# A change to a kernel

A Trainium2 kernel in raw Bass. Each change is traced through the code before it is run; then its result is given, and at the end why.

## The inputs

The reference program's inputs, by name, type and shape:

~~~text
x: float32 [3125, 256]
src: int32 [53125]
dst: int32 [53125]
edge_weight: float32 [53125]
L0_gnn_W0: float32 [128, 256]
L0_gnn_b0: float32 [128]
L0_gnn_W1: float32 [128, 128]
L0_gnn_b1: float32 [128]
L0_mix_wq: float32 [256, 256]
L0_mix_wk: float32 [256, 256]
L0_mix_wv: float32 [256, 256]
L0_mix_wo: float32 [256, 256]
L0_mix_bo: float32 [256]
L0_mix_ln_k_g: float32 [64]
L0_mix_ln_k_b: float32 [64]
L0_mix_ln_v_g: float32 [64]
L0_mix_ln_v_b: float32 [64]
L0_ffn_gate_w: float32 [256, 8]
L0_ffn_gate_b: float32 [8]
L0_ffn_w1: float32 [8, 256, 1024]
L0_ffn_b1: float32 [8, 1024]
L0_ffn_w2: float32 [8, 1024, 256]
L0_ffn_b2: float32 [8, 256]
~~~

## The kernel

This version passes the check below. Parts that the changes do not touch are left out, as marked.

~~~python
from contextlib import ExitStack, contextmanager
import concourse.bass as bass
from concourse import mybir
from concourse.alu_op_type import AluOpType as ALU
F32 = mybir.dt.float32
BF16 = mybir.dt.bfloat16
F16 = mybir.dt.float16
I32 = mybir.dt.int32
ACT = mybir.ActivationFunctionType
AX_X = mybir.AxisListType.X
ds = bass.ds
N = 3125
E = 53125
D = 256
H = 128
P = 128
NT = 25
NE = 8
# ... lines 19 to 23 left out
F = 1024
NH = 8
HD = 64
FMAX = 3.4028234663852886e38
LAST = N - (NT - 1) * P
NP = NT * P
NR = NT + 1
# ... lines 31 to 33 left out
ET = E // EP
WC = 18
C2 = WC // 2
WIN = P * WC
SW = NR * WC
GROUPS = ((0, 2), (2, 6), (6, 11), (11, 16), (16, 21), (21, 25))
KT = 5
OWN = 1024.0
# ... lines 42 to 49 stand in the diff
UNITS += [[(j, NT - 1) for j in range(i, min(i + 4, NT))] for i in range(0, NT, 4)]
NU = len(UNITS)
NC = 32
LEAD = NT
ROOT_SEED = float(0x5F3759DF)
Z1 = STRIPS[:NS - 2] + [[20, 21], [22, 23], [24]]
NZ = len(Z1)
GATES = Z1[:NZ - 2] + [[22, 23, 24]]
# ... lines 58 to 73 left out
HOT_IT, BUILD_IT, APPLY_IT = 2, 3, 4
# ... lines 75 to 83 left out
def graph_program(nc, a, out):
    ctx = ExitStack()
    with ctx:
        def sb(name, shape, dt=F32):
            return ctx.enter_context(nc.sbuf_tensor(name, shape, dt))
        def sem(name):
            return ctx.enter_context(nc.semaphore(name))
# ... lines 91 to 95 left out
        XX = sb("XX", [P, NT, ROW])
        XN, X1 = XX[:, :, 0:D], XX[:, :, D:2 * D]
# ... lines 98 to 101 left out
        RING = sb("RING", [P, 5, 2560])
# ... lines 103 to 105 left out
        ring = RING[:, :, :].rearrange("p s n -> p (s n)")
# ... lines 107 to 113 left out
        iota_s = hb[:, 3375:3609].bitcast(BF16)
        fresh = hb[:, 3609:3843].bitcast(BF16)
# ... lines 116 to 119 left out
        wq_n = hb[:, 5376:5888].rearrange("p (r n) -> p r n", r=2)
        woT = hb[:, 5888:6400].rearrange("p (r n) -> p r n", r=2)
# ... lines 122 to 139 left out
        zts = [W[:, 2048 + 512 * i:2560 + 512 * i] for i in range(2)]
        tbuf = [W[:, 3072 + 512 * i:3584 + 512 * i].rearrange("p (t n) -> p t n", n=H) for i in range(2)]
        wk_n = ring[:, 0:512].rearrange("p (r n) -> p r n", r=2)
        wv_n = ring[:, 512:1024].rearrange("p (r n) -> p r n", r=2)
        wo_n = ring[:, 1024:1536].rearrange("p (r n) -> p r n", r=2)
        W0_n = ring[:, 1536:1792]
        W1_n = ring[:, 1792:1920]
# ... lines 147 to 152 stand in the diff
        e_dst = xtf[0:EP, 0:ET].bitcast(I32)
        e_src = xtf[0:EP, ET:2 * ET].bitcast(I32)
        e_val = xtf[0:EP, 2 * ET:3 * ET]
        e_dstf = xtf[0:EP, 3 * ET:4 * ET]
        e_srcf = xtf[0:EP, 4 * ET:5 * ET]
        e_dot = xtf[0:EP, 2176:2176 + P]
        e_iota = xtf[:, 3200:6400]
        e_row = ring[0:EP, 0:NP]
        e_tile = ring[:, NP:2 * NP]
        e_int = ring[:, 2 * NP:3 * NP].bitcast(I32)
        e_chunk = ring[:, 3 * NP:3 * NP + 2560]
        w1s = [xtf[:, 0:2048].rearrange("p (c f) -> p c f", c=2), ring[:, 0:2048].rearrange("p (c f) -> p c f", c=2)]
        w2s = [xtf[:, 2048:4096].rearrange("p (c f) -> p c f", c=8), ring[:, 2048:4096].rearrange("p (c f) -> p c f", c=8)]
        xtb = [xtf[:, 4096 + 1024 * i:5120 + 1024 * i].rearrange("p (t n) -> p t n", n=D) for i in range(2)]
        xbT = ring[:, 4096:6144].rearrange("p (s c f) -> p s c f", s=2, c=2)
        b2_b = ring[:, 6144:6144 + NE * D]
        xbs = ring[:, 8192:8192 + 8 * ROW].rearrange("p (s c f) -> p s c f", s=2, c=4)
# ... lines 170 to 173 left out
        iota_n = sb("iota_n", [P, P])
        iota_k = sb("iota_k", [P, 2 * P], F16)
# ... lines 176 to 178 left out
        ident = sb("ident", [P, P])
        ident_b = sb("ident_b", [P, P], BF16)
        own_b = sb("own_b", [P, P], BF16)
        before = sb("before", [P, P], BF16)
# ... lines 183 to 186 left out
        wkvT = sb("wkvT", [P, 2, 512])
        W0T = sb("W0T", [P, 2, H])
        W1T = sb("W1T", [P, H])
        b1T = sb("b1T", [P, F // P, NE])
        gate_w = sb("gate_w", [P, 2, NE])
        gate_b = sb("gate_b", [P, NE])
        bo_b = sb("bo_b", [P, D])
# ... lines 194 to 200 stand in the diff
        kvc = sb("kvc", [P, 2])
        blank = W[:, 2048:2048 + ROW]
        M = W[:, 3364:3876].rearrange("p (c n) -> p c n", c=2)
        nmx = sb("nmx", [P, 2, 4])
        rsum = sb("rsum", [P, 2, 4])
        rrec = sb("rrec", [P, 2, 4])
        gate = wkvT[:, :, :].rearrange("p c n -> p (c n)")
# ... lines 208 to 222 left out
        bst = sb("bst", [P, NT, 6])
        lnm = sb("lnm", [P, NT])
        lnr = sb("lnr", [P, NT])
        lna = sb("lna", [P, NT])
        lnb = sb("lnb", [P, NT])
        ps = ctx.enter_context(nc.psum_tensor("ps", [P, 8, 512], F32))
# ... lines 229 to 231 left out
        RANK = 5
        MISC = 6
        PROD = 7
        HNB = 5
        MIXB = 6
        TURN = (2, 7)
        XTB = 3
# ... lines 239 to 245 stand in the diff
        s_constv = sem("s_constv")
        s_cnt0 = sem("s_cnt0")
        s_tot0 = sem("s_tot0")
        s_base = sem("s_base")
        s_win = [sem(f"s_win{g}") for g in range(len(GROUPS))]
        s_dve = sem("s_dve")
        s_scan = sem("s_scan")
# ... lines 253 to 274 left out
        s_mrd = sem("s_mrd")
        s_bo = sem("s_bo")
        s_xn = sem("s_xn")
        s_stats = sem("s_stats")
        s_var = sem("s_var")
        s_root = sem("s_root")
        s_rstd = sem("s_rstd")
# ... lines 282 to 288 stand in the diff
        s_prod = sem("s_prod")
        s_sq = sem("s_sq")
        s_hvar = sem("s_hvar")
        s_hroot = sem("s_hroot")
        s_khat = sem("s_khat")
        s_kvt = sem("s_kvt")
        s_vsum = sem("s_vsum")
# ... lines 296 to 359 left out
        @block.sync
        def _(sp):
            flat = lambda name: a[name].rearrange("(p t) -> p t", t=ET)
            sp.dma_start(dflat, flat("dst")).then_inc(s_dst, 16)
            sp.wait_ge(s_base, 1)
            for g, (t0, t1) in enumerate(GROUPS):
                with sp.Fori(t0, t1) as j:
# ... lines 367 to 372 stand in the diff
                for to, cols in ((xbuf_dram, blank[:, 0:D]), (rbuf_dram, blank[:, D:ROW])):
                    w = D if to is xbuf_dram else RES
                    sp.dma_start(to[i * XS:(i + 1) * XS, :].rearrange("(p c) d -> p c d", p=P), cols.unsqueeze(1).to_broadcast([P, XS // P, w])).then_inc(s_xz, 16)
            sp.wait_ge(s_rounds, 1)
            with more_rounds(sp):
                sp.wait_ge(s_mixp, NT)
                sp.wait_ge(s_app, NU)
# ... lines 380 to 384 left out
                sp.dma_start(e_src, flat("src")).then_inc(m_load, 16)
                sp.dma_start(e_val, flat("edge_weight")).then_inc(m_load, 16)
                wide = adj_dram[0:30].rearrange("(k c) p n -> k c p n", c=5)
                def put(c, jj, last):
# ... lines 389 to 392 left out
                    to = adj_dram[31, :, jj * P:(jj + 1) * P] if last else adj_dram[30][:, ds(c * 5 * P + jj * P, P)]
                    sp.dma_start(to, e_tile[:, 6 * 512:NP]).then_inc(m_store, 16)
# ... lines 395 to 418 left out
            def before(t0, t1):
                last = min(t1, NT - 1)
                sp.dma_start(out[t0 * P:last * P, :].rearrange("(t p) d -> p t d", p=P), X1[:, t0:last, :]).then_inc(s_pre, 16)
                if t1 == NT:
                    sp.dma_start(out[last * P:N, :], X1[0:LAST, last, :]).then_inc(s_pre, 16)
# ... lines 424 to 463 left out
        def _(gp):
            gp.iota(ints[:, 0:NT], pattern=[[P, NT]], base=0, channel_multiplier=0).then_inc(s_const, 1)
            gp.memset(ones_f[:, :], 1.0).then_inc(s_const, 1)
            gp.memset(X1[:, NT - 1, :], 0.0).then_inc(s_zero, 1)
            gp.iota(ids, pattern=[[P, NT]], base=0, channel_multiplier=1).then_inc(s_zero, 1)
            gp.iota(ints[:, 32:32 + P], pattern=[[1, P]], base=0, channel_multiplier=0).then_inc(s_const, 1)
            gp.iota(ints[:, 160:160 + 2 * P], pattern=[[1, P], [0, 2]], base=1 + int(OWN), channel_multiplier=0).then_inc(s_const, 1)
            gp.iota(ints[:, 416:416 + SW], pattern=[[1, NR], [0, WC]], base=0, channel_multiplier=0).then_inc(s_const, 1)
            gp.iota(ints[:, 900:900 + SW], pattern=[[0, NR], [1, WC]], base=0, channel_multiplier=0).then_inc(s_const, 1)
            gp.iota(ints[:, 1400:1400 + 2 * NR], pattern=[[1, NR], [0, 2]], base=0, channel_multiplier=0).then_inc(s_const, 1)
            gp.wait_ge(s_const, 2)
            gp.affine_select(out=before_f, in_=ones_f[:, :], compare_op=ALU.is_gt, fill=0.0,
                             base=0, pattern=[[1, P]], channel_multiplier=-1).then_inc(s_const, 1)
            gp.affine_select(out=ident[:, :], in_=ones_f[:, :], compare_op=ALU.is_equal, fill=0.0,
# ... lines 478 to 483 stand in the diff
                    j = it - 1
                    w1, w2, w3 = (recs[:, f, j * NR:(j + 1) * NR] for f in (2, 3, 4))
                    gp.wait_ge(s_recrd, j + 1)
                    gp.tensor_tensor(w1, w1, w2, ALU.add).then_inc(s_wpart, 1)
                    gp.wait_ge(s_wpart, j + 1)
# ... lines 489 to 495 stand in the diff
                    gp.wait_ge(s_khat, m + 1)
                    ge(gp, s_vsum, m)
                    gp.tensor_tensor(vacc.rearrange("p (c n) -> p c n", c=2), vacc.rearrange("p (c n) -> p c n", c=2), khat[m % 2][:, 2:4, 0:P], ALU.add).then_inc(s_vsum, 1)
            gp.wait_ge(s_m, 1)
            gp.memset(blank, 0.0).then_inc(s_blank, 1)
            gp.wait_ge(s_blank, 1)
            gp.memset(blank[:, ROW - 1:ROW].bitcast(I32), NOWHERE).then_inc(s_zero, 1)
# ... lines 503 to 509 left out
            def scatter(k):
                gp.wait_ge(s_slot, k + 1)
                gp.wait_ge(s_xn2, k + 1)
                for j in GATES[k]:
                    n = P if j < NT - 1 else LAST
                    gp.indirect_dma_start(xbuf_dram[:, :], bass.IndirectOffsetOnAxis(ap=sidx[0:n, j:j + 1], axis=0),
                                          XX[0:n, j, 0:D], None, bounds_check=NE * XS - 1, oob_is_err=False).then_inc(s_disp, 16)
            def scatter_rest(k):
                gp.wait_ge(s_prob, k + 1)
                for j in GATES[k]:
                    n = P if j < NT - 1 else LAST
# ... lines 521 to 527 left out
            for k in range(NGT - 2, NGT):
                scatter_rest(k)
            gp.wait_ge(s_pre, 16 * 2)
            for e in range(NE):
                for c in range(4):
                    n = min(P, CAPX - c * P)
                    gp.wait_ge(s_row, 4 * e + c + 1)
                    gp.indirect_dma_start(out[:, :], bass.IndirectOffsetOnAxis(ap=xbs[0:n, e % 2, c, 2 * D + 1:ROW].bitcast(I32), axis=0),
# ... lines 536 to 547 stand in the diff
                            (gvb[:, 0, :], a["L0_mix_ln_v_g"].partition_broadcast(P)), (gvb[:, 1, :], a["L0_mix_ln_v_b"].partition_broadcast(P)),
                            (cols[:, 0:1], col("L0_gnn_b0")),
# ... lines 550 to 565 stand in the diff
                nc.scalar.copy(XT[:, :, j * P:(j + 1) * P], ps[:, MISC, D:2 * D].rearrange("p (c n) -> p c n", c=2)).then_inc(s_xt, 1)
            def squares(m):
                g, i = m // KT, m % KT
                act.wait_ge(s_prod, m + 1)
                ge(act, s_khat, m - 5)
                nc.scalar.copy(KC[m % 6], ps[:, PROD, :])
                ge(act, s_sq, m)
                for h in range(NH):
                    head = nc.scalar.activation(sq[:, h * HD:(h + 1) * HD], ps[:, PROD, h * HD:(h + 1) * HD], ACT.Square,
                                                accum_out=hvar[:, g % 2, i * NH + h:i * NH + h + 1])
                head.then_inc(s_sq, 1)
            def kept(j):
                act.wait_ge(s_slotted, j + 1)
                nc.scalar.copy(recs[:, :, j * NR:(j + 1) * NR], ps[:, MISC, 0:5 * NR].rearrange("p (f s) -> p f s", f=5)).then_inc(s_recrd, 1)
# ... lines 580 to 585 left out
            def evac(u):
# ... lines 587 to 592 left out
                nc.scalar.copy(RING[:, n % 2, u % 5 * 512:u % 5 * 512 + w], ps[:, u % 2, 0:w]).then_inc(s_bev, 1)
                if u == last_unit(n):
                    act.wait_ge(s_bev, u + 1)
                    w = 5 * 512 if n < NC - 1 else 5 * P
                    act.dma_start(adj_dram[n, :, 0:w], RING[:, n % 2, 0:w]).then_inc(s_ast[n % 2], 16)
            def strip_out(k):
                w = len(STRIPS[k]) * P
# ... lines 600 to 605 stand in the diff
                if it < NT:
                    turned(it)
                    if it + 3 < NT:
                        normal(it + 3)
                if it in range(KT, NT + 1, KT):
# ... lines 611 to 616 stand in the diff
                if 0 <= u < LEAD:
                    weigh(u)
                if 1 <= it <= NT:
                    kept(it - 1)
                if 0 <= u < NU:
# ... lines 622 to 627 stand in the diff
                act.wait_ge(s_zc, Z_ENDS[l][k])
                ge(act, s_zt[l], k - 1)
                if l == 0:
                    nc.scalar.activation(zts[k % 2][:, 0:w], ps[:, k % 2, 0:w], ACT.Identity, bias=cols[:, 0:1]).then_inc(s_zev[l], 1)
                else:
                    nc.scalar.copy(zts[k % 2][:, 0:w], ps[:, k % 2, 0:w]).then_inc(s_zev[l], 1)
            def ex(l, k):
                act.wait_ge(s_nm[l], k + 1)
                ge(act, s_sm[0] if l == 0 else s_sum[1], k - 1)
                for i in range(len((STRIPS, Z1)[l][k])):
                    src = ps[:, TURN[k % 2], i * P:(i + 1) * P] if l == 0 else ebuf[k % 2][:, i, :]
                    last = nc.scalar.activation(ebuf[k % 2][:, i, :], src, ACT.Exp, bias=nmx[:, k % 2, i:i + 1], accum_out=rsum[:, k % 2, i:i + 1])
# ... lines 640 to 644 left out
            def xtout(k):
# ... lines 646 to 649 left out
                for b in range(i0 // 2, (i0 + n + 1) // 2):
                    w = min(2, i0 + n - 2 * b)
                    last = nc.scalar.copy(xtb[g % 2][:, 2 * b:2 * b + w, :], ps[:, XTB + b, 0:w * D].rearrange("p (t n) -> p t n", n=D))
                last.then_inc(s_xtb, 1)
            def exp8(k):
                t = slice(GATES[k][0], GATES[k][-1] + 1)
# ... lines 656 to 685 left out
            def rows_out(e, s):
                for c in range(2):
                    act.wait_ge(s_xbt, 2 * e + c + 1)
                    nc.scalar.copy(xbT[:, s, c, :], ps[:, c, :]).then_inc(s_xbv, 1)
            def hidden(e):
                for f in range(8):
# ... lines 692 to 694 left out
                    nc.scalar.activation(hmT[:, f, 0:CAPX], ps[:, 2 + f % 3, 0:CAPX], ACT.Relu, bias=b1T[:, f, e:e + 1]).then_inc(s_hidv, 1)
# ... lines 696 to 701 left out
        def _(dve):
            v = nc.vector
            chain = [0]
            def link(ins):
                chain[0] += 1
                ins.then_inc(s_dve, 1)
                dve.wait_ge(s_dve, chain[0])
            def variance(t):
                me, se, mo, so = bst[:, t, 1], bst[:, t, 2], bst[:, t, 4], bst[:, t, 5]
                link(v.tensor_tensor(lnm[:, t], me, mo, ALU.add))
                link(v.tensor_scalar(lnm[:, t], lnm[:, t], 0.5, None, ALU.mult))
                link(v.tensor_tensor(lna[:, t], me, mo, ALU.subtract))
                link(v.scalar_tensor_tensor(out=lna[:, t], in0=lna[:, t], scalar=0.25, in1=lna[:, t], op0=ALU.mult, op1=ALU.mult))
                link(v.tensor_tensor(lnb[:, t], se, so, ALU.add))
                link(v.scalar_tensor_tensor(out=lnb[:, t], in0=lnb[:, t], scalar=1.0 / D, in1=lna[:, t], op0=ALU.mult, op1=ALU.add))
                v.tensor_scalar(lnb[:, t], lnb[:, t], EPS, None, ALU.add).then_inc(s_var, 1)
            def rstd(t, roots):
                dve.wait_ge(s_root, roots)
                link(v.reciprocal(lna[:, t], lnr[:, t]))
                link(v.tensor_tensor(lna[:, t], lna[:, t], lnb[:, t], ALU.mult))
                link(v.tensor_tensor(lnr[:, t], lnr[:, t], lna[:, t], ALU.add))
                link(v.tensor_scalar(lnr[:, t], lnr[:, t], 0.5, None, ALU.mult))
                link(v.reciprocal(lnr[:, t], lnr[:, t]))
# ... lines 725 to 743 stand in the diff
            v.tensor_scalar(own_b[:, :], ident[:, :], OWN, None, ALU.mult)
            v.tensor_scalar(iota_e[:, :], ints[:, 32:32 + NE], 1.0 / NE, None, ALU.mult)
            v.tensor_scalar(last_e[:, :], ints[:, 32:32 + NE], float(XS), float(CAPX - 1), ALU.mult, ALU.add)
            link(v.memset(base_b[:, :], 0.0))
            v.tensor_scalar(base_b[0:1, :], ints[0:1, 32:32 + NE], float(XS), None, ALU.mult)
            v.memset(base_b[32:33, :], -1.0)
            v.tensor_copy(upto_b[:, :], upto[:, :])
# ... lines 751 to 755 left out
            v.engine_nop().then_inc(s_constv, 1)
            dve.wait_ge(s_constv, 1)
            def prepare(g):
                t0, t1 = GROUPS[g]
                n, m = slice(t0 * WC, t1 * WC), slice(0, (t1 - t0) * WC)
                dve.wait_ge(s_win[g], 16 * 3 * (t1 - t0))
                v.tensor_copy(srcf[:, m], src_w[:, n])
                v.tensor_copy(dstf[:, m], dst_w[:, n])
                field = lambda f: pay[:, t0 * C2:t1 * C2, f, :]
# ... lines 765 to 767 left out
                each = lambda x: x[:, t0:t1].unsqueeze(2).to_broadcast([P, t1 - t0, WC])
                v.tensor_scalar(quo[:, m], srcf[:, m], 1.0 / P, 0.5 / P - 0.5, ALU.mult, ALU.add)
                v.tensor_tensor(field(0).rearrange("p (t c) i -> p t c i", c=C2), dstf[:, m].rearrange("p (t c i) -> p t c i", c=C2, i=2),
                                thr[:, t0:t1].unsqueeze(2).unsqueeze(3).to_broadcast([P, t1 - t0, C2, 2]), ALU.subtract)
                link(v.tensor_tensor(pairs(val_w[:, n]), pairs(val_w[:, n]), field(2), ALU.subtract))
                v.tensor_scalar(quo[:, m], quo[:, m], MAGIC, MAGIC, ALU.add, ALU.subtract)
                v.scalar_tensor_tensor(out=pairs(inv[:, m]), in0=field(0), scalar=float(P - 1), in1=field(0), op0=ALU.subtract, op1=ALU.mult)
# ... lines 775 to 777 left out
                link(v.tensor_tensor(field(4), pairs(val_w[:, n]), field(3), ALU.subtract))
# ... lines 779 to 782 left out
            def spread(j):
# ... lines 784 to 787 left out
                link(v.tensor_tensor(ohs[b].rearrange("p (s c) -> p s c", c=WC), iota_s.rearrange("p (s c) -> p s c", c=WC),
                                     g.unsqueeze(1).to_broadcast([P, NR, WC]), ALU.is_equal))
                v.tensor_tensor_scan(out=scan[b], data0=fresh, data1=ohs[b], initial=0.0, op0=ALU.mult, op1=ALU.add).then_inc(s_scan, 1)
                v.tensor_tensor(ohp[b].rearrange("p (c s i) -> p c s i", s=NR, i=2),
                                iota_sp.rearrange("p (s i) -> p s i", i=2).unsqueeze(1).to_broadcast([P, C2, NR, 2]),
                                g.rearrange("p (c i) -> p c i", i=2).unsqueeze(2).to_broadcast([P, C2, NR, 2]), ALU.is_equal)
            def slot(j):
# ... lines 795 to 797 left out
                v.tensor_reduce(rk, ps[:, RANK, 0:SW].rearrange("p (s c) -> p c s", c=WC), AX_X, ALU.max).then_inc(s_ranked, 1)
                dve.wait_ge(s_ranked, j + 1)
                ge(dve, s_slotted, j - 1)
                v.tensor_tensor(ohk[b].rearrange("p (c k i) -> p c k i", k=P, i=2),
                                iota_k[:, :].rearrange("p (k i) -> p k i", i=2).unsqueeze(1).to_broadcast([P, C2, P, 2]),
                                rk.rearrange("p (c i) -> p c i", i=2).unsqueeze(2).to_broadcast([P, C2, P, 2]), ALU.is_equal)
                v.tensor_tensor(V[:, b, :].rearrange("p (c f s i) -> p c f s i", f=5, s=NR, i=2),
                                ohp[b].rearrange("p (c s i) -> p c s i", s=NR, i=2).unsqueeze(2).to_broadcast([P, C2, 5, NR, 2]),
                                pay[:, j * C2:(j + 1) * C2, :, :].unsqueeze(3).to_broadcast([P, C2, 5, NR, 2]),
                                ALU.mult).then_inc(s_pay, 1)
            def head_var(g):
                dve.wait_ge(s_sq, KT * (g + 1))
                v.tensor_scalar(hvar[:, g % 2, :], hvar[:, g % 2, :], 1.0 / HD, EPS, ALU.mult, ALU.add).then_inc(s_hvar, 1)
# ... lines 811 to 818 left out
            def normed(m):
# ... lines 820 to 822 left out
                v.tensor_tensor(khat[m % 2][:, :, 0:P].rearrange("p g (h d) -> p g h d", d=HD), KC[m % 6].rearrange("p (g h d) -> p g h d", g=4, d=HD),
                                hrs[:, g % 2, i * NH:(i + 1) * NH].rearrange("p (g h) -> p g h", g=4).unsqueeze(3).to_broadcast([P, 4, 2, HD]), ALU.mult).then_inc(s_khat, 1)
            def hots(u):
# ... lines 826 to 835 left out
                grid = lambda f: field(f).unsqueeze(2).to_broadcast([P, n, P])
                every = iota_n[:, :].unsqueeze(1).to_broadcast([P, n, P])
                v.tensor_tensor(h[:, 0, 0:n, :], every, grid(0), ALU.is_equal).then_inc(s_eq, 1)
                own = [t for t, g in b if t == g]
                if own:
                    i = own[0] * NR + EXTRA
                    v.tensor_scalar(h[:, 0, 4, :], iota_n[:, :], recs[:, 0, i:i + 1], recs[:, 2, i:i + 1], ALU.is_equal, ALU.mult)
                    v.tensor_scalar(h[:, 1, 4, :], iota_n[:, :], recs[:, 1, i:i + 1], None, ALU.is_equal)
                last = v.tensor_tensor(h[:, 1, 0:n, :], every, grid(1), ALU.is_equal)
                if u >= LEAD:
                    dve.wait_ge(s_eq, u + 1)
                    last = v.tensor_tensor(h[:, 0, 0:n, :], h[:, 0, 0:n, :], grid(2), ALU.mult)
# ... lines 848 to 857 left out
            def mixed(m):
                dve.wait_ge(s_mixp, m + 1)
                dve.wait_ge(s_bo, m + 1)
                v.tensor_tensor(X1[:, m, :], X1[:, m, :], ps[:, MIXB, 0:D], ALU.add).then_inc(s_mrd, 1)
            def kv_tail():
                dve.wait_ge(s_kvt, NT)
                dve.wait_ge(s_vtot, 1)
                for c in range(2):
                    sv = ps[:, PROD, c * P:(c + 1) * P].rearrange("p (h d) -> p h d", d=HD)
                    g_v = gvb[:, 0, :].unsqueeze(1).to_broadcast([P, 2, HD])
                    b_v = gvb[:, 1, :].unsqueeze(1).to_broadcast([P, 2, HD])
                    t = sq[:, 0:P].rearrange("p (h d) -> p h d", d=HD)
                    u = sq[:, P:2 * P].rearrange("p (h d) -> p h d", d=HD)
                    k2 = kvp[:, c, :].rearrange("p (h d) -> p h d", d=HD)
                    link(v.tensor_tensor(k2, ps[:, KVACC, c * (P + 1):c * (P + 1) + P].rearrange("p (h d) -> p h d", d=HD), g_v, ALU.mult))
# ... lines 873 to 875 left out
                    link(v.tensor_scalar(k2, k2, cols[:, 1:2], None, ALU.mult))
                    link(v.tensor_tensor(t, sv, g_v, ALU.mult))
                    link(v.tensor_scalar(u, b_v, float(N), None, ALU.mult))
                    link(v.tensor_tensor(t, t, u, ALU.add))
                    link(v.tensor_scalar(t, t, cols[:, 2:3], None, ALU.mult))
                    link(v.tensor_tensor(k2, k2, t, ALU.add))
                    link(v.tensor_scalar(k2, k2, 1.0 / N, None, ALU.mult))
# ... lines 883 to 905 stand in the diff
                turn = it in range(KT, NT + 1, KT)
                if turn:
                    head_var(it // KT - 1)
                if 1 <= it < NT:
# ... lines 910 to 915 stand in the diff
                    head_scale(it // KT - 1)
                if KV_LAG <= it < NT + KV_LAG:
                    normed(it - KV_LAG)
                u = it - HOT_IT
                if 0 <= u < NU:
                    hots(u)
                if u - 5 in ends[:-1]:
# ... lines 923 to 946 left out
            with more_rounds(dve):
# ... lines 948 to 960 left out
                with dve.Fori(0, NT) as j:
                    with dve.Fori(0, ET) as c:
                        dve.wait_ge(m_mm, j * ET + c + 1)
                        v.tensor_scalar(e_dot, iota_n[0:EP, :], e_dstf[:, ds(c, 1)], e_val[:, ds(c, 1)], ALU.is_equal, ALU.mult)
# ... lines 965 to 967 left out
                    v.tensor_scalar(e_dstf, e_dstf, float(P), None, ALU.subtract).then_inc(m_prep, 1)
# ... lines 969 to 985 left out
            for k in range(NS):
                b, n = k % 2, len(STRIPS[k])
                t = slice(4 * k, 4 * k + n)
                dve.wait_ge(s_zt[0], k + 1)
                v.tensor_reduce(nmx[:, b, 0:n], ps[:, TURN[b], 0:n * P].rearrange("p (t n) -> p t n", n=P), AX_X, ALU.max, negate=True).then_inc(s_nm[0], 1)
                dve.wait_ge(s_ex[0], k + 1)
                link(v.reciprocal(rrec[:, b, 0:n], rsum[:, b, 0:n]))
                v.tensor_tensor(S0[:, t, :], ebuf[b][:, 0:n, :], rrec[:, b, 0:n].unsqueeze(2).to_broadcast([P, n, P]), ALU.mult).then_inc(s_sm[0], 1)
# ... lines 994 to 996 left out
                link(v.tensor_tensor(X1[:, t, 0:H], X1[:, t, 0:H], tbuf[b][:, 0:n, :], ALU.add))
            span = lambda k: slice(Z1[k][0], Z1[k][-1] + 1)
            block_of = lambda k: slice(GATES[k][0], GATES[k][-1] + 1)
            def biased(k):
                b, n = k % 2, len(Z1[k])
                dve.wait_ge(s_zt[1], k + 1)
                link(v.tensor_tensor(ebuf[b][:, 0:n, :], ps[:, TURN[b], 0:n * P].rearrange("p (t n) -> p t n", n=P),
                                     gb1_b[:, :].unsqueeze(1).to_broadcast([P, n, P]), ALU.add))
                v.tensor_reduce(nmx[:, b, 0:n], ebuf[b][:, 0:n, :], AX_X, ALU.max, negate=True).then_inc(s_nm[1], 1)
            def summed(k):
# ... lines 1007 to 1009 left out
                for i, j in enumerate(Z1[k]):
                    last = v.scalar_tensor_tensor(out=tbuf[b][:, i, :], in0=ebuf[b][:, i, :], scalar=rrec[:, b, i:i + 1], in1=HB[:, j, H:D],
                                                  op0=ALU.mult, op1=ALU.add)
                last.then_inc(s_sum[1], 1)
            def finished(k):
                b, n, t = k % 2, len(Z1[k]), span(k)
                dve.wait_ge(s_tanh[1], k + 1)
                v.tensor_tensor(X1[:, t, H:D], X1[:, t, H:D], tbuf[b][:, 0:n, :], ALU.add).then_inc(s_x1, 1)
            def moments(k):
                dve.wait_ge(s_x1, k + 1)
                for j in Z1[k]:
                    last = v.bn_stats(bst[:, j, :], X1[:, j, :])
                link(last)
                for j in Z1[k]:
                    last = v.bn_aggr(mv[:, j, :], bst[:, j, :])
                link(last)
            def root(k):
# ... lines 1027 to 1031 left out
                for _ in range(3):
# ... lines 1033 to 1035 left out
            def chosen(k):
                n, t = len(GATES[k]), block_of(k)
                wide = lambda x: x.unsqueeze(2).to_broadcast([P, n, NE])
                each = lambda x: x.unsqueeze(1).to_broadcast([P, n, NE])
# ... lines 1040 to 1042 left out
                for i, j in enumerate(GATES[k]):
                    last = v.scalar_tensor_tensor(out=tb8[:, j, :], in0=ps[:, LGB, i * NE:(i + 1) * NE], scalar=nr[:, 1, j:j + 1], in1=gate_b[:, :],
# ... lines 1045 to 1047 left out
                link(v.tensor_reduce(best, tb, AX_X, ALU.max))
                v.tensor_tensor(tb, tb, wide(best), ALU.subtract).then_inc(s_tb, 1)
                dve.wait_ge(s_tb, k + 1)
                link(v.scalar_tensor_tensor(out=tc, in0=tb, scalar=0.0, in1=each(iota_e[:, :]), op0=ALU.is_lt, op1=ALU.add))
                link(v.tensor_reduce(eid, tc, AX_X, ALU.min))
                if n > 3:
                    link(v.tensor_tensor(OH8[:, t, :], each(iota_e[:, :]), wide(eid), ALU.is_equal))
                    prefix(k)
                    v.engine_nop().then_inc(s_one8, 1)
# ... lines 1057 to 1062 left out
            def normal(k):
                for j in GATES[k]:
                    last = v.tensor_scalar(XN[:, j, :], X1[:, j, :], mv[:, j, 0:1], nr[:, 1, j:j + 1], ALU.subtract, ALU.mult)
                last.then_inc(s_xn2, 1)
            def slotted(k):
# ... lines 1068 to 1071 left out
                link(v.tensor_tensor(tc, place, last_e[:, :].unsqueeze(1).to_broadcast([P, n, NE]), ALU.is_gt))
# ... lines 1073 to 1075 left out
                v.tensor_reduce(sidx[:, t], td, AX_X, ALU.max).then_inc(s_slot, 1)
            def prob(k):
                t = block_of(k)
                dve.wait_ge(s_exp8, k + 1)
                link(v.tensor_reduce(rt[:, 2, t], ta8[:, t, :], AX_X, ALU.add))
# ... lines 1081 to 1121 left out
            def yblock(e, s):
                for c in range(4):
# ... lines 1124 to 1134 left out
                    link(v.scalar_tensor_tensor(out=over[0:n, :], in0=y, scalar=-FMAX, in1=over[0:n, :], op0=ALU.is_lt, op1=ALU.subtract))
                    v.scalar_tensor_tensor(out=over[0:n, :], in0=over[0:n, :], scalar=-10000.0, in1=xbs[0:n, s, c, D:2 * D], op0=ALU.mult, op1=ALU.add)
                    link(v.copy_predicated(y, nanm[0:n, :], zpad[0:n, :].to_broadcast([n, D])))
                    v.tensor_tensor(y, y, over[0:n, :], ALU.add).then_inc(s_row, 1)
            dve.wait_ge(s_b2, 16)
            for e in range(NE):
                dve.wait_ge(s_res[e % 2], 16 * (e // 2 + 1))
                yblock(e, e % 2)
        @block.tensor
        def _(pe):
            def flip(dst, src, n=P):
                return nc.tensor.transpose(dst, src, ident[0:n, 0:n])
# ... lines 1147 to 1165 stand in the diff
                b = j % 2
                sc = scan[b].rearrange("p (s c) -> p s c", c=WC)
                pe.wait_ge(s_scan, j + 1)
                ge(pe, s_ranked, j)
                o = ps[:, RANK, 0:SW]
                nc.tensor.matmul(o, before[:, :], sc[:, :, WC - 1:WC].to_broadcast([P, NR, WC]), start=True, stop=False)
                nc.tensor.matmul(o, ident_b[:, :], scan[b], start=False, stop=False)
# ... lines 1173 to 1182 left out
            def turn(m):
# ... lines 1184 to 1186 left out
                flip(ps[:, MISC, D:D + P], XN[:, m, 0:P])
                flip(ps[:, MISC, D + P:2 * D], XN[:, m, P:2 * P]).then_inc(s_turned, 1)
            def product(m):
                pe.wait_ge(s_xt, m + 1)
                ge(pe, s_sq, m)
                for c in range(2):
                    last = nc.tensor.matmul(ps[:, PROD, :], XT[:, c, m * P:(m + 1) * P], wkvT[:, c, :], start=(c == 0), stop=(c == 1))
# ... lines 1194 to 1234 left out
            def nodes(ht, i):
                c0, c1 = (ht[:, c, i * P:(i + 1) * P] for c in range(2))
                flip(ps[:, HNB, 0:P], c0)
                flip(ps[:, HNB, P:2 * P], c1)
                nc.tensor.matmul(ps[:, HNB, D:D + H], c0, W0T[:, 0, :], start=True, stop=False, skip_group_check=True)
                last_of_nodes[0] = nc.tensor.matmul(ps[:, HNB, D:D + H], c1, W0T[:, 1, :], start=False, stop=True, skip_group_check=True)
            def mix(m):
                pe.wait_ge(s_mv, 1)
                ge(pe, s_mrd, m)
# ... lines 1244 to 1257 stand in the diff
                    pe.wait_ge(s_found, 1)
                    pe.wait_ge(s_recrd, NT)
                    for c in range(2):
                        nc.tensor.matmul(ps[:, MISC, NE:2 * NE], ones_f[:, :], gate_w[:, c, :], start=(c == 0), stop=(c == 1))
                    nc.tensor.matmul(ps[0:1, MISC, 0:1], found[:, :], ones_f[:, 0:1], start=True, stop=True).then_inc(s_found, 1)
                if 0 <= it - BUILD_IT < NU:
                    build(it - BUILD_IT)
# ... lines 1265 to 1272 left out
                if it == T1_AT:
                    pe.wait_ge(s_kvp, 1)
                    pe.wait_ge(s_rounds, 1)
                    for c in range(2):
                        last = nc.tensor.matmul(ps[:, MIXB, c * D:(c + 1) * D], kvp[:, c, :], wq_n[:, c, :], start=True, stop=True)
                    last.then_inc(s_t1, 1)
                if it == M_AT:
                    pe.wait_ge(s_t1v, 1)
                    for i in range(2):
                        for c in range(2):
                            last = nc.tensor.matmul(ps[:, PROD, i * D:(i + 1) * D], t1s[:, c, i * P:(i + 1) * P], woT[:, c, :], start=(c == 0), stop=(c == 1))
                    last.then_inc(s_m, 1)
                if 0 <= it - APPLY_IT < NU:
                    apply(it - APPLY_IT)
# ... lines 1287 to 1331 left out
            def strip(l, k, inserts):
# ... lines 1333 to 1345 left out
                for j in range(NT):
# ... lines 1347 to 1359 left out
                    for f in inserts.get(j, ()):
                        f()
            def turns(l, k):
# ... lines 1363 to 1368 left out
                for i in range(len((STRIPS, Z1)[l][k])):
                    o, z = ps[:, TURN[b], i * P:(i + 1) * P], zts[b][:, i * P:(i + 1) * P]
                    last = flip(o, z) if l == 0 else nc.tensor.matmul(o, z, W1T[:, :], start=True, stop=True)
                last.then_inc(s_zt[l], 1)
            def gate_turn(k):
                pe.wait_ge(s_x1, k + 1)
                ge(pe, s_xtb, k)
                for j in Z1[k]:
                    i = j - GATES[gate_of(k)][0]
                    for c in range(2):
                        last = flip(ps[:, XTB + i // 2, i % 2 * D + c * P:i % 2 * D + (c + 1) * P], X1[:, j, c * P:(c + 1) * P])
# ... lines 1380 to 1390 left out
            def counts(k):
                n, t0 = len(GATES[k]), GATES[k][0]
# ... lines 1393 to 1395 left out
                onehot = lambda m: OH8[:, t0:t0 + m, :].rearrange("p t e -> p (t e)")
                nc.tensor.matmul(o, upto_b[:, :], onehot(n), start=True, stop=False, skip_group_check=True)
                if n > 3:
                    sums = OHS[:, t0:t0 + n, :].rearrange("p t e -> p (t e)")
                else:
                    sums = OHS[:, t0:t0 + 1, :].to_broadcast([P, n, NE])
                    for i in range(1, n):
                        nc.tensor.matmul(ps[:, CNB, i * NE:n * NE], ones_b[:, :], onehot(n - i), start=False, stop=False, skip_group_check=True)
                nc.tensor.matmul(o, ones_b[:, :], base_b[:, :].unsqueeze(1).to_broadcast([P, n, NE]), start=False, stop=False, skip_group_check=True)
# ... lines 1405 to 1428 left out
            def rows_in(e, s):
                pe.wait_ge(s_wl[s], 48 * (e // 2 + 1))
                ge(pe, s_xbv, 2 * e)
                for c in range(2):
                    for b in range(4):
                        last = flip(ps[:, c, b * P:(b + 1) * P], xbs[:, s, b, c * P:(c + 1) * P])
# ... lines 1435 to 1459 left out
_INS = ["x", "src", "dst", "edge_weight", "L0_gnn_W0", "L0_gnn_b0", "L0_gnn_W1", "L0_gnn_b1", "L0_mix_wq", "L0_mix_wk", "L0_mix_wv",
        "L0_mix_wo", "L0_mix_bo", "L0_mix_ln_k_g", "L0_mix_ln_k_b", "L0_mix_ln_v_g", "L0_mix_ln_v_b", "L0_ffn_gate_w", "L0_ffn_gate_b",
        "L0_ffn_w1", "L0_ffn_b1", "L0_ffn_w2", "L0_ffn_b2"]
def kernel(**inputs):
# ... lines 1464 to 1472 left out
    out = nc.dram_tensor("out_0", (N, D), F32, kind="ExternalOutput").ap()
# ... lines 1474 to 1476 left out
~~~

## The check

Each version is built for the chip and then run in the instruction-level simulator with its race detector on. The run must end, and the outputs must be finite and agree with the reference within bounds. A version can fail by a data race, a semaphore race, a deadlock, NaN or inf, wrong values, a read of memory that it has not written, or a refusal by the build. The simulator fills memory that was never written with NaN and refuses most reads of bytes that still belong to an earlier tile. The race detector takes semaphore waits and drains, with what follows from them, as order. Queue order serves between TensorE's matmuls and transposes, except in the row-tile case below; on another engine it does not order a compute instruction's write after an earlier compute instruction's read, whatever the distance. It also counts as data races, when nothing orders them, two engines on one PSUM bank and 32-partition quadrant, reads included; two matmuls from different row tiles of one tiling mode into one bank and quadrant; and two Pool instructions in which different Q7 cores both read or both write the same 16 partitions, the cores being counted from each operand's start partition. A wait on an engine's compute instruction covers its earlier compute instructions. Most reads of SBUF or PSUM bytes last written under another tensor's name are refused, padding included.

## Change 1, to the kernel above

~~~diff
--- before.py
+++ after.py
@@ -42,8 +42,9 @@
 MAGIC = float(1.5 * 2 ** 23)
 CHUNK = 391
 EPS = 1e-5
-NWL = 18
-NTR = 23
+NWL = 16
+XG = ((0, 6), (6, 13), (13, 19), (19, 25))
+STATS_AT = {0: 1, 2: 2, 4: 3}
 STRIPS = [list(range(4 * k, min(4 * k + 4, NT))) for k in range(7)]
 NS = len(STRIPS)
 UNITS = [[(j, s) for s in STRIPS[k]] for k in range(NS - 1) for j in range(NT)]
@@ -147,6 +148,8 @@
         b1_n = ring[0:NE, 1920:2944]
         ints = ring[:, 3000:4536].bitcast(I32)
         before_f = ring[:, 4600:4728]
+        blk = ring[:, 4728:4856]
+        cen = ring[:, 4856:4984]
         KC = [ring[:, 5120 + 512 * i:5632 + 512 * i] for i in range(5)] + [RY[:, 5554:6066]]
         hot = [ring[:, 7680 + 1280 * i:8960 + 1280 * i].rearrange("p (a g n) -> p a g n", a=2, n=P) for i in range(4)]
         slot_of = [2, 3, 4, 0, 1]
@@ -194,7 +197,6 @@
         gb1_b = sb("gb1_b", [P, H])
         gvb = sb("gvb", [P, 2, HD])
         cols = sb("cols", [P, 3])
-        hm = sb("hm", [P, 2, NH])
         hvar = sb("hvar", [P, 2, KT * NH])
         hrs = sb("hrs", [P, 2, KT * NH])
         hta = sb("hta", [P, KT * NH])
@@ -239,7 +241,10 @@
         LGB = 5
         CNB = 6
         s_dst = sem("s_dst")
-        s_x = sem("s_x")
+        s_x = [sem(f"s_xg{g}") for g in range(len(XG))]
+        s_kvw = sem("s_kvw")
+        s_blk = sem("s_blk")
+        s_cen = sem("s_cen")
         s_zero = sem("s_zero")
         s_blank = sem("s_blank")
         s_const = sem("s_const")
@@ -282,7 +287,6 @@
         s_w = sem("s_w")
         s_wt = sem("s_wt")
         s_wtc = sem("s_wtc")
-        s_wtv = sem("s_wtv")
         s_xz = sem("s_xz")
         s_turned = sem("s_turned")
         s_xt = sem("s_xt")
@@ -367,6 +371,12 @@
                     first = sp.value_load(base_i[0:1, ds(j, 1)], min_val=0, max_val=E - WIN)
                     for to, name in ((src_w, "src"), (dst_w, "dst"), (val_w, "edge_weight")):
                         sp.dma_start(to[:, ds(j * WC, WC)], a[name][ds(first, WIN)].rearrange("(p c) -> p c", c=WC)).then_inc(s_win[g], 16)
+                for x in {0: (1,), 1: (2, 3)}.get(g, ()):
+                    t0, last = XG[x][0], min(XG[x][1], NT - 1)
+                    sp.dma_start(X1[:, t0:last, :], a["x"][t0 * P:last * P, :].rearrange("(j p) d -> p j d", p=P)).then_inc(s_x[x], 16)
+                    if XG[x][1] == NT:
+                        sp.wait_ge(s_zero, 1)
+                        sp.dma_start(X1[0:LAST, last, :], a["x"][last * P:N, :]).then_inc(s_x[x], 16)
             sp.wait_ge(s_zero, 3)
             for i in range(8):
                 sp.wait_ge(s_bev, 44 + 10 * i)
@@ -478,6 +488,11 @@
                              base=0, pattern=[[1, P]], channel_multiplier=-1).then_inc(s_const, 1)
             gp.affine_select(out=upto[:, :], in_=ones_f[:, :], compare_op=ALU.is_ge, fill=0.0,
                              base=0, pattern=[[1, P]], channel_multiplier=-1).then_inc(s_const, 1)
+            gp.wait_ge(s_const, 10)
+            gp.memset(blk, 0.0).then_inc(s_blk, 1)
+            gp.wait_ge(s_blk, 1)
+            for r in range(2):
+                gp.memset(blk[r * HD:(r + 1) * HD, r * HD:(r + 1) * HD], -1.0 / HD).then_inc(s_blk, 1)
             gp.wait_ge(s_w, 16 * NWL)
             for it in range(NT + KV_LAG + 1):
                 if 1 <= it <= NT:
@@ -489,7 +504,7 @@
                     gp.tensor_tensor(w1, w1, w3, ALU.add).then_inc(s_wsum, 1)
                 if it < NT:
                     gp.wait_ge(s_xn, it + 1)
-                    gp.wait_ge(s_stats, NT)
+                    gp.wait_ge(s_stats, it + 1)
                     gp.tensor_tensor(X1[:, it, :], X1[:, it, :], bo_b[:, :], ALU.add).then_inc(s_bo, 1)
                 if it > KV_LAG:
                     m = it - KV_LAG - 1
@@ -536,12 +551,12 @@
                                           ybs[0:n, e % 2, c, :], None, bounds_check=N - 1, oob_is_err=False).then_inc(s_out[e % 2], 16)
         @block.scalar
         def _(act):
-            act.wait_ge(s_zero, 1)
-            act.dma_start(X1[:, 0:NT - 1, :], a["x"][0:(NT - 1) * P, :].rearrange("(j p) d -> p j d", p=P)).then_inc(s_x, 16)
-            act.dma_start(X1[0:LAST, NT - 1, :], a["x"][(NT - 1) * P:N, :]).then_inc(s_x, 16)
             half = lambda name: a[name].rearrange("(r p) n -> p r n", p=P)
             col = lambda name: a[name].rearrange("(p a) -> p a", a=1)
-            for to, src in ((wk_n, half("L0_mix_wk")), (wv_n, half("L0_mix_wv")), (wo_n, half("L0_mix_wo")), (wq_n, half("L0_mix_wq")),
+            act.dma_start(wk_n, half("L0_mix_wk")).then_inc(s_kvw, 16)
+            act.dma_start(wv_n, half("L0_mix_wv")).then_inc(s_kvw, 16)
+            act.dma_start(X1[:, 0:XG[0][1], :], a["x"][0:XG[0][1] * P, :].rearrange("(j p) d -> p j d", p=P)).then_inc(s_x[0], 16)
+            for to, src in ((wo_n, half("L0_mix_wo")), (wq_n, half("L0_mix_wq")),
                             (W0_n, a["L0_gnn_W0"]), (W1_n, a["L0_gnn_W1"]), (b1_n, a["L0_ffn_b1"]), (gate_w[:, :, :], half("L0_ffn_gate_w")),
                             (bo_b[:, :], a["L0_mix_bo"].partition_broadcast(P)), (gb1_b[:, :], a["L0_gnn_b1"].partition_broadcast(P)),
                             (gate_b[:, :], a["L0_ffn_gate_b"].partition_broadcast(P)),
@@ -550,16 +565,21 @@
                             (cols[0:HD, 1:2], col("L0_mix_ln_k_g")), (cols[HD:P, 1:2], col("L0_mix_ln_k_g")),
                             (cols[0:HD, 2:3], col("L0_mix_ln_k_b")), (cols[HD:P, 2:3], col("L0_mix_ln_k_b"))):
                 act.dma_start(to, src).then_inc(s_w, 16)
-            act.wait_ge(s_wt, NTR)
-            for to, bank in ((wkvT[:, 0, :], ps[:, 4, :]), (wkvT[:, 1, :], ps[:, 5, :]),
-                             (woT, ps[:, 6, :].rearrange("p (r n) -> p r n", r=2)), (W0T[:, :, :], ps[:, 7, 0:2 * P].rearrange("p (r n) -> p r n", r=2)),
-                             (W1T[:, :], ps[:, 7, 2 * P:3 * P]), (b1T[:, :, :], ps[:, 7, 3 * P:3 * P + 64].rearrange("p (f e) -> p f e", e=NE))):
-                nc.scalar.copy(to, bank).then_inc(s_wtc, 1)
-            act.wait_ge(s_var, 1)
-            nc.scalar.activation(lnr[:, :], lnb[:, :], ACT.Sqrt).then_inc(s_root, 1)
+            act.wait_ge(s_wt, 1)
+            for c in range(2):
+                nc.scalar.copy(wkvT[:, c, :], ps[:, 4 + c, :]).then_inc(s_wtc, 1)
             act.wait_ge(s_constv, 1)
-            act.wait_ge(s_rstd, 1)
+            def others_out():
+                act.wait_ge(s_wt, 2)
+                for to, bank in ((woT, ps[:, 3, :].rearrange("p (r n) -> p r n", r=2)), (W0T[:, :, :], ps[:, 4, 0:2 * P].rearrange("p (r n) -> p r n", r=2)),
+                                 (W1T[:, :], ps[:, 4, 2 * P:3 * P]), (b1T[:, :, :], ps[:, 4, 3 * P:3 * P + 64].rearrange("p (f e) -> p f e", e=NE))):
+                    nc.scalar.copy(to, bank).then_inc(s_wtc, 1)
+            def roots(g):
+                t = slice(*XG[g])
+                act.wait_ge(s_var, g + 1)
+                nc.scalar.activation(lnr[:, t], lnb[:, t], ACT.Sqrt).then_inc(s_root, 1)
             def normal(j):
+                act.wait_ge(s_rstd, [j < t1 for _, t1 in XG].index(True) + 1)
                 nc.scalar.activation(XN[:, j, :], X1[:, j, :], ACT.Identity, bias=lnb[:, j:j + 1], scale=lnr[:, j:j + 1]).then_inc(s_xn, 1)
             def turned(j):
                 act.wait_ge(s_turned, j + 1)
@@ -600,6 +620,7 @@
                 act.wait_ge(s_app, strip_end(k) + 1)
                 ge(act, s_hnt, 4 * (k - 1))
                 nc.scalar.copy(hTs[k % 2][:, 0, 0:w], ps[:, ACC, 0:w]).then_inc(s_hevA, 1)
+            roots(0)
             for j in range(3):
                 normal(j)
             for it in range(NU + 3):
@@ -611,6 +632,8 @@
                     g = it // KT - 1
                     act.wait_ge(s_hvar, g + 1)
                     nc.scalar.activation(hrs[:, g % 2, :], hvar[:, g % 2, :], ACT.Sqrt).then_inc(s_hroot, 1)
+                if it in STATS_AT:
+                    roots(STATS_AT[it])
                 if it < NT:
                     squares(it)
                 u = it - BUILD_IT
@@ -622,6 +645,8 @@
                     evac(u)
                     if u - 1 in [strip_end(k) for k in range(NS)]:
                         strip_out(strip_of(u - 1))
+                if it == 1:
+                    others_out()
             strip_out(NS - 1)
             def zout(l, k):
                 w = len((STRIPS, Z1)[l][k]) * P
@@ -725,19 +750,22 @@
             dve.wait_ge(s_const, 1)
             link(v.tensor_copy(thr[:, :], ints[:, 0:NT]))
             v.tensor_scalar(tile_no[:, :], thr[:, :], 1.0 / P, None, ALU.mult)
+            dve.wait_ge(s_const, 6)
+            v.tensor_copy(iota_n[:, :], ints[:, 32:32 + P])
+            v.tensor_copy(iota_k[:, :], ints[:, 160:160 + 2 * P])
+            v.tensor_copy(iota_s, ints[:, 416:416 + SW])
+            v.tensor_scalar(fresh, ints[:, 900:900 + SW], 1.0, None, ALU.min)
+            dve.wait_ge(s_const, 10)
+            dve.wait_ge(s_blk, 3)
+            v.tensor_tensor(cen, blk, ident[:, :], ALU.add).then_inc(s_cen, 1)
             dve.wait_ge(s_dst, 16)
             link(v.tensor_copy(samp, dflat.rearrange("p (k r) -> p k r", r=25)[:, :, 0]))
             link(v.tensor_tensor(cmp.rearrange("p (j k) -> p j k", k=17), samp.unsqueeze(1).to_broadcast([EP, NT, 17]),
                                  thr[0:EP, :].unsqueeze(2).to_broadcast([EP, NT, 17]), ALU.is_lt))
             v.tensor_reduce(cnt, cmp.rearrange("p (j k) -> p j k", k=17), AX_X, ALU.add).then_inc(s_cnt0, 1)
-            dve.wait_ge(s_const, 10)
-            v.tensor_copy(iota_n[:, :], ints[:, 32:32 + P])
-            v.tensor_copy(iota_k[:, :], ints[:, 160:160 + 2 * P])
             dve.wait_ge(s_tot0, 1)
             link(v.tensor_scalar(base_f, ps[0:1, 0, 0:NT], 25.0, -25.0, ALU.mult, ALU.add))
             v.tensor_scalar(base_i[:, :], base_f, 0.0, float(E - WIN), ALU.max, ALU.min).then_inc(s_base, 1)
-            v.tensor_copy(iota_s, ints[:, 416:416 + SW])
-            v.tensor_scalar(fresh, ints[:, 900:900 + SW], 1.0, None, ALU.min)
             v.tensor_copy(iota_sp, ints[:, 1400:1400 + 2 * NR])
             v.tensor_copy(before[:, :], before_f)
             v.tensor_copy(ident_b[:, :], ident[:, :])
@@ -883,23 +911,20 @@
                     link(v.memset(kvp[0:HD, c, HD:P], 0.0))
                     link(v.memset(kvp[HD:P, c, 0:HD], 0.0))
                 v.engine_nop().then_inc(s_kvp, 1)
+            def stats(g):
+                dve.wait_ge(s_x[g], 16 if XG[g][1] < NT else 32)
+                for j in range(*XG[g]):
+                    v.bn_stats(bst[:, j, :], X1[:, j, :]).then_inc(s_stats, 1)
+                dve.wait_ge(s_stats, XG[g][1])
+                variance(slice(*XG[g]))
+            def scales(g):
+                t = slice(*XG[g])
+                rstd(t, g + 1)
+                v.scalar_tensor_tensor(out=lnb[:, t], in0=lnm[:, t], scalar=-1.0, in1=lnr[:, t], op0=ALU.mult, op1=ALU.mult).then_inc(s_rstd, 1)
+            stats(0)
+            scales(0)
             prepare(0)
             spread(0)
-            dve.wait_ge(s_x, 32)
-            for j in range(NT):
-                v.bn_stats(bst[:, j, :], X1[:, j, :]).then_inc(s_stats, 1)
-            dve.wait_ge(s_stats, NT)
-            every_tile = slice(0, NT)
-            variance(every_tile)
-            dve.wait_ge(s_wtc, 6)
-            for c in range(2):
-                link(v.tensor_reduce(hm[:, c, :], wkvT[:, c, :].rearrange("p (h d) -> p h d", d=HD), AX_X, ALU.add))
-                link(v.tensor_scalar(hm[:, c, :], hm[:, c, :], 1.0 / HD, None, ALU.mult))
-                w = wkvT[:, c, :].rearrange("p (h d) -> p h d", d=HD)
-                link(v.tensor_tensor(w, w, hm[:, c, :].unsqueeze(2).to_broadcast([P, NH, HD]), ALU.subtract))
-            v.engine_nop().then_inc(s_wtv, 1)
-            rstd(every_tile, 1)
-            v.scalar_tensor_tensor(out=lnb[:, :], in0=lnm[:, :], scalar=-1.0, in1=lnr[:, :], op0=ALU.mult, op1=ALU.mult).then_inc(s_rstd, 1)
             ends = [strip_end(k) for k in range(NS)]
             starts = [t0 for t0, _ in GROUPS]
             for it in range(NU + 8):
@@ -910,6 +935,10 @@
                     if it in starts:
                         prepare(starts.index(it))
                     spread(it)
+                if it - 1 in STATS_AT:
+                    scales(STATS_AT[it - 1])
+                if it in STATS_AT:
+                    stats(STATS_AT[it])
                 if 1 <= it <= NT:
                     slot(it - 1)
                 if turn:
@@ -1147,19 +1176,24 @@
             pe.wait_ge(s_const, 10)
             pe.wait_ge(s_cnt0, 1)
             nc.tensor.matmul(ps[0:1, 0, 0:NT], ones_f[0:EP, 0:1], cnt, start=True, stop=True).then_inc(s_tot0, 1)
-            pe.wait_ge(s_w, 16 * NWL)
+            pe.wait_ge(s_kvw, 32)
+            pe.wait_ge(s_cen, 1)
             for w, name in enumerate((wk_n, wv_n)):
                 for r in range(2):
                     for c in range(2):
-                        flip(ps[:, 4 + c, w * D + r * P:w * D + (r + 1) * P], name[:, r, c * P:(c + 1) * P]).then_inc(s_wt, 1)
-            for r in range(2):
+                        last = nc.tensor.matmul(ps[:, 4 + c, w * D + r * P:w * D + (r + 1) * P], name[:, r, c * P:(c + 1) * P], cen, start=True, stop=True)
+            last.then_inc(s_wt, 1)
+            def others():
+                pe.wait_ge(s_w, 16 * NWL)
+                for r in range(2):
+                    for c in range(2):
+                        flip(ps[:, 3, c * D + r * P:c * D + (r + 1) * P], wo_n[:, r, c * P:(c + 1) * P])
                 for c in range(2):
-                    flip(ps[:, 6, c * D + r * P:c * D + (r + 1) * P], wo_n[:, r, c * P:(c + 1) * P]).then_inc(s_wt, 1)
-            for c in range(2):
-                flip(ps[:, 7, c * P:(c + 1) * P], W0_n[:, c * P:(c + 1) * P]).then_inc(s_wt, 1)
-            flip(ps[:, 7, 2 * P:3 * P], W1_n).then_inc(s_wt, 1)
-            for f in range(8):
-                flip(ps[:, 7, 3 * P + f * NE:3 * P + (f + 1) * NE], b1_n[:, f * P:(f + 1) * P], NE).then_inc(s_wt, 1)
+                    flip(ps[:, 4, c * P:(c + 1) * P], W0_n[:, c * P:(c + 1) * P])
+                flip(ps[:, 4, 2 * P:3 * P], W1_n)
+                for f in range(8):
+                    last = flip(ps[:, 4, 3 * P + f * NE:3 * P + (f + 1) * NE], b1_n[:, f * P:(f + 1) * P], NE)
+                last.then_inc(s_wt, 1)
             pe.wait_ge(s_constv, 1)
             pe.wait_ge(s_base, 1)
             def ranks(j):
@@ -1244,14 +1278,17 @@
                 for c in range(2):
                     last = nc.tensor.matmul(ps[:, MIXB, 0:D], XT[:, c, m * P:(m + 1) * P], M[:, c, :], start=(c == 0), stop=(c == 1))
                 last.then_inc(s_mixp, 1)
-            pe.wait_ge(s_wtc, 6)
-            pe.wait_ge(s_wtv, 1)
             turn(0)
+            pe.wait_ge(s_wtc, 2)
             for it in range(NU + 4):
                 if it < NT:
                     product(it)
                 if it < NT:
                     ranks(it)
+                if it == 1:
+                    others()
+                if it == APPLY_IT:
+                    pe.wait_ge(s_wtc, 6)
                 if 1 <= it <= NT:
                     slots(it - 1)
                 if it == NT + 1:
~~~

### Trace

1. The diff, hunk by hunk.
   - Constants: `NWL` 18→16, `NTR` dropped, `XG` and `STATS_AT` added.
   - Ring views: `blk` 4728:4856 and `cen` 4856:4984.
   - `hm` dropped.
   - Semaphores: `s_x` becomes a list of four; `s_kvw`, `s_blk`, `s_cen` added; `s_wtv` dropped.
   - SP: loads X1 groups 1 to 3.
   - Pool: three memsets of `blk`; the bias add waits `s_stats` at `it + 1`.
   - ACT: loads wk, wv and X1 group 0; weight copies split in two; `roots(g)`; `normal` waits `s_rstd`.
   - DVE: iota copies moved earlier, `cen` built, `stats`/`scales` per group.
   - PE: weights multiplied by `cen` into banks 4 and 5; `others` into banks 3 and 4; moved waits.

2. Counts. The remaining `s_w` list is wo, wq, W0, W1, b1, gate_w, bo, gb1, gate_b (9), gvb twice (11), five cols (16). That matches `NWL = 16`. `s_kvw` gets 32 from two DMAs, and PE waits for 32, so no partial count is trusted. `s_x[3]` gets two DMAs, and `stats(3)` waits 32; the others wait 16.

3. Pool constants. `s_const` increments run: thr iota 1, ones 2, ints 32 is 3, 160 is 4, 416 is 5, 900 is 6, 1400 is 7, then three selects to 10. DVE's `wait_ge(s_const, 6)` therefore covers 32, 160, 416 and 900, which are exactly the four sources it reads next. The 1400 read still comes after the wait for 10.

4. `blk`. Could the partial memsets race with the whole one? The r=1 memset starts at partition 64, so core 0 handles 64-79 where core 4 did before. The Trainium skill's GPSIMD page says consecutive Pool instructions are no barrier between cores. `gp.wait_ge(s_blk, 1)` stands between, and only the first memset can meet it. The two partial memsets touch disjoint partitions. The next Pool write, the X1 add at it=0, waits `s_xn`, which follows from ACT after `s_wt`, PE after `s_cen`, DVE after `s_blk` 3. Ordered.

5. `blk` and `cen` storage. ints end at 4536, before_f at 4728, and KC starts at 5120, so both are free. RING slot 1 spans 2560:5120 and is written by `evac` for odd chunks. Does that overtake the `cen` read? `build(0)` sits on PE at it=3, after the `cen` matmuls, and evac copies build's bank. The wait lines in evac are left out, but the copied data comes from those builds. wo, W0, W1 and b1 (1024:2944) are now read at PE it=1, still ahead of build(0).

6. Mathematics. `matmul(out, name_block, cen)` gives out[i,n] = sum over k of name[k,i]·cen[k,n], which is name[n,i] minus the mean over n's 64-wide head block, since `cen` is ident plus a block diagonal of -1/64. This equals transpose followed by the removed `hm` subtraction, over both k and v halves. Each matmul has start and stop, and nothing accumulates across regions in one bank.

7. PSUM banks. `turn(0)` now precedes the `s_wtc` wait. It writes MISC, bank 6, which no longer holds weights. `product` (bank 7) and `ranks` (bank 5) come after `wait_ge(s_wtc, 2)`, so ACT's reads of 4 and 5 are complete. `others` at it=1 writes 3 and 4 after that same wait. Does some accumulator already use 3 or 4? ACC and KVACC numbers are left out. apply starts at it=4, after `wait_ge(s_wtc, 6)` in the same iteration. The kv accumulation needs khat, which needs `head_var(0)` on `s_sq` 5, hence product(4); no kv matmul can succeed before it=4. The exact line position is unseen.

8. X1 loading. ACT loads tiles 0-5; SP loads 6-12, 13-18, 19-23, and rows 0-52 of tile 24 after `wait_ge(s_zero, 1)`. The first `s_zero` increment is the X1 tile-24 memset, so zero and DMA do not collide. `stats(3)` inherits the order through `s_x[3]`. The Pool bias add needs `s_xn` it+1 (ACT read done) and `s_stats` it+1 (bn_stats read done); bn_stats increments come in tile order, 6, 13, 19, 25. Both readers are covered.

9. Statistics slices. For g=0, `variance` links every step, `s_var` 1, ACT root into lnr 0:6, `s_root` 1, then rstd. `lnb` is overwritten only after ACT has read it and after the linked lna product. Other groups touch other columns. `normal(6)` computes index 1, waits `s_rstd` 2; `normal(24)` waits 4.

10. Deadlock by hand. DVE's cen needs only Pool; PE waits cnt0 and cen; DVE's tot0 wait is met by PE before the kvw wait. ACT copies at `s_wt` 1, then roots(0) answers scales(0). DVE it=0: stats(1); ACT it=0: turned(0), normal(3), roots(1); DVE it=1: scales(1). normal(6) at ACT it=3 finds `s_rstd` 2. Pair 2/3: stats(2) precedes hots(0) on DVE, so ACT's roots(2) is not held by later work. Pair 4/5: ACT reaches roots(3) after turned(4) and normal(7), and DVE reaches stats(3) after slot(2) and hots(1), whose records come from ACT it≤2. SP's loads wait only on base, windows and s_zero. No cycle is visible.

11. PE `others` waits all `s_w`, free-running DMAs. ACT's others_out at the end of it=1 follows `kept(0)`, which needs slots(0), after `others` on PE. PE needs `s_wtc` 6 only at it=4. Closes.

12. Removed waits. DVE no longer waits `s_wtc`, which gave it order after `s_w`. Its printed reads of cols and gvb in `kv_tail` follow `s_kvt` NT, which PE reaches after `others`. ACT's cols bias reads also follow `s_wt` 2. Pool keeps its own `s_w` wait for bo_b.

13. Moved copies. `iota_s` and `fresh` in hb 3375:3843 are now written before samp and cmp. The places of dflat, samp and cmp are left out; an overlap cannot be shown from the printed lines.

14. Weighing. No fault was followed to an end. The riskiest new access is `others` writing banks 3 and 4 in the running loop; `wait_ge(s_wtc, 2)` before it and `wait_ge(s_wtc, 6)` at APPLY_IT close it. The remaining doubt is in the unseen hb layout and bank numbers. The forecast is a pass.

Verdict before the run: it passes the check (chance of passing: 77 in 100).

### Result

The version passed the check. It also gave the right result on a Trainium2 chip.

## Why change 1 passed

A near version failed with a data race:

~~~text
RaceCondition: Serialization hazard (Pool instruction with Q7 core 4 writing SBUF partitions 64-79 then Pool instruction with Q7 core 0 writing SBUF partitions 64-79): the earlier instruction is Pool instruction #17 and engine Pool is only synchronized with Pool instructions through #7 when the current instruction issues; two Q7 cores both reading, or both writing, the same 16 SBUF partitions at the same time can corrupt data and hang the Pool engine (seen on trn2 hardware). Make the Pool engine wait for the earlier instruction's completion before it issues the current one.
Earlier instruction:
[cut]
~~~

From that version to this one:

~~~diff
--- before.py
+++ after.py
@@ -489,7 +489,9 @@
             gp.affine_select(out=upto[:, :], in_=ones_f[:, :], compare_op=ALU.is_ge, fill=0.0,
                              base=0, pattern=[[1, P]], channel_multiplier=-1).then_inc(s_const, 1)
+            gp.wait_ge(s_const, 10)
+            gp.memset(blk, 0.0).then_inc(s_blk, 1)
+            gp.wait_ge(s_blk, 1)
             for r in range(2):
-                for c in range(2):
-                    gp.memset(blk[r * HD:(r + 1) * HD, c * HD:(c + 1) * HD], -1.0 / HD if r == c else 0.0).then_inc(s_blk, 1)
+                gp.memset(blk[r * HD:(r + 1) * HD, r * HD:(r + 1) * HD], -1.0 / HD).then_inc(s_blk, 1)
             gp.wait_ge(s_w, 16 * NWL)
             for it in range(NT + KV_LAG + 1):
@@ -755,5 +757,5 @@
             v.tensor_scalar(fresh, ints[:, 900:900 + SW], 1.0, None, ALU.min)
             dve.wait_ge(s_const, 10)
-            dve.wait_ge(s_blk, 4)
+            dve.wait_ge(s_blk, 3)
             v.tensor_tensor(cen, blk, ident[:, :], ALU.add).then_inc(s_cen, 1)
             dve.wait_ge(s_dst, 16)
~~~

The easiest place to break was the set of Pool memsets of `blk`. `gp.memset(blk[r * HD:(r + 1) * HD, ...])` with r = 1 starts at partition 64, so Q7 core 0 writes partitions 64-79. Every 128-partition Pool write before it starts at 0 and uses core 4 there. The rule comes from the check and the message: two cores writing the same 16 partitions need a completion wait or an explicit drain between them.

The line that keeps it right is `gp.wait_ge(s_blk, 1)`. Only the whole-tile memset can meet it, and by the check's rule a wait on a compute instruction covers the engine's earlier compute instructions, the `affine_select` writes included. `gp.wait_ge(s_const, 10)` already waits for those selects.

The near version had neither wait. Its r = 0 memsets cover only partitions 0-63, so the message's "Q7 core 4 writing SBUF partitions 64-79" cannot be one of them. The earlier instruction is likely the last `affine_select`, into `upto`; the message's cut text does not name it. Its "Q7 core 0 writing SBUF partitions 64-79" fits the r = 1 memset.

After the memsets, the X1 add, again core 4 on 64-79, waits `s_xn`. That follows `s_cen`, which follows `dve.wait_ge(s_blk, 3)`. The bank and statistics reorderings also ran clean.

The trace in hindsight. Step 4 decided it: it found the core 0 and core 4 overlap and the closing `gp.wait_ge(s_blk, 1)`. It tested only the whole-tile memset as the earlier writer and left the `affine_select` writes unmentioned; the same wait covers them.

Step 9's "`variance` links every step" is false: six of its seven instructions are linked, and the seventh raises `s_var`. Step 10's "SP's loads wait only on base, windows and s_zero" is false: SP raises `s_win` and waits for `s_base` and, for tile 24, `s_zero`.

Steps 5, 7 and 13 rested partly on left-out lines. The pass settles for the check that banks 3 and 4, the ring columns and the moved `iota_s` and `fresh` writes do not collide; the chip run showed the right result.

To carry over. To be checked when a Pool instruction is added with an operand that starts at a partition other than 0: count the Q7 cores from that start and check that a completion wait or an explicit drain separates it from Pool accesses of the same kind (both reads or both writes) before and after that put other cores on the same 16 partitions.
